# A change to a kernel

A Trainium2 kernel in raw Bass. Each change is traced through the code before it is run; then its result is given, and at the end why.

## The inputs

The reference program's inputs, by name, type and shape:

~~~text
L0_attn_x: float32 [2, 2048, 256]
L0_attn_W_q: float32 [256, 256]
L0_attn_W_k: float32 [256, 256]
L0_attn_W_v: float32 [256, 256]
L0_attn_W_o: float32 [256, 256]
L0_ffn_w_router: float32 [256, 16]
L0_ffn_w_fc: float32 [16, 256, 128]
L0_ffn_w_gate: float32 [16, 256, 128]
L0_ffn_w_proj: float32 [16, 128, 256]
L0_c: float32 [2, 256]
L0_wmod: float32 [256, 1536]
L1_attn_Wq: float32 [256, 256]
L1_attn_Wk: float32 [256, 256]
L1_attn_Wv: float32 [256, 256]
L1_attn_Wo: float32 [256, 256]
L1_ffn_W_qkv: float32 [256, 768]
L1_ffn_b_qkv: float32 [768]
L1_ffn_W_gate: float32 [256, 8]
L1_ffn_b_gate: float32 [8]
L1_ffn_W_experts: float32 [8, 256, 256]
L1_ffn_b_experts: float32 [8, 256]
L1_c: float32 [2, 256]
L1_wmod: float32 [256, 1536]
~~~

## The kernel

This version passes the check below. Parts that the changes do not touch are left out, as marked.

~~~python
from collections import namedtuple
from contextlib import ExitStack
import numpy as np
import concourse.bass as bass
from concourse import mybir
ALU = mybir.AluOpType
ACT = mybir.ActivationFunctionType
AX = mybir.AxisListType
F32 = mybir.dt.float32
BF16 = mybir.dt.bfloat16
F32R = mybir.dt.float32r
I32 = mybir.dt.int32
U32 = mybir.dt.uint32
ds = bass.ds
P = 128
B, T, D = 2, 2048, 256
NH, HD = 16, 16
NT = B * T // P
TPB = T // P
G = 512
TPG = G // P
GPB = T // G
KH = D // P
HG = 4
NHG = NH // HG
# ... lines 26 to 33 left out
PAIRS = 2
E0, CAP = 16, 256
SLOTS = E0 * B * CAP
# ... lines 37 to 82 left out
def ln_normalize(nc, dve, m, ln, n, tile, z_free):
# ... lines 84 to 88 left out
    for t in range(TPG):
        nc.vector.tensor_scalar(ln.z[:, t], m.x[:, ds(tile + t, 1)].rearrange("p a d -> p (a d)"),
                                ln.mv[:, t, 0:1], ln.rstd[:, t:t + 1], ALU.subtract, ALU.mult).then_inc(ln.z_ready, 1)
# ... lines 92 to 101 left out
def ln_shift(nc, act, m, ln, n, b, layer, which, h_free=lambda: None, slot=0):
# ... lines 103 to 119 left out
def split_vector_lo(nc, dve, sp, n, a):
    dve.wait_ge(sp.hi_ready, n * 4 + a + 1)
    nc.vector.tensor_tensor(sp.parts[:, a, 1], sp.whole[:, a], sp.parts[:, a, 0].bitcast(F32), ALU.subtract).then_inc(sp.lo_ready, 1)
# ... lines 123 to 138 left out
NB = GPB * NHG
LEAD = 8
MAXI = HG * TPG * 2
FIRST = MAXI + 2 * LEAD
CUTS = 32
NQ, NK, NSH = 16 * 6, 16 * 6, 16 * 2 * NSHIFT
def attention_inputs(ctx, nc, tag):
    sb, _, sem = allocators(ctx, nc, tag)
    return named(q=sb("q_sb", [P, QR, PAIRS, G], F32R), k=[sb("k_sb0", [P, PAIRS, T], F32R)],
                 part_max=sb("part_max", [P, 2, MAXI, 2]), row_max=sb("row_max", [P, HG * TPG]),
                 max_parts=sb("max_parts", [P, CUTS], F32R), max_cols=sb("max_cols", [P, CUTS]),
                 q_loaded=[sem(f"q_loaded{r}") for r in range(QR)], k_loaded=[sem(f"k_loaded{r}") for r in range(2)],
                 rows_set=sem("rows_set"), slot_ready=sem("slot_ready"), slot_taken=sem("slot_taken"),
                 rowmax_step=sem("rowmax_step"), cols_ready=sem("cols_ready"), cols_stored=sem("cols_stored"),
                 shift_stored=sem("shift_stored"))
def set_shift_rows(nc, k, ai):
    for half in range(2):
        row = half * HROWS + SHIFT0
        nc.gpsimd.memset(k[:].bitcast(F32)[row:row + NSHIFT], -1.0).then_inc(ai.rows_set, 1)
def maximum_parts(k):
    return k // (TPG * GPB), k // GPB % TPG, k % GPB
def first_maxima(nc, pe, ai, ps, beside=lambda k: None):
    pe.wait_ge(ai.rows_set, 2)
# ... lines 162 to 175 left out
def take_first_maxima(nc, dve, ai, ps, beside=lambda k: None):
# ... lines 177 to 182 left out
def row_maxima(nc, dve, ai, n, j, s, taken):
    if s == 0:
        dve.wait_ge(ai.slot_taken, taken)
        for half in range(2):
            parts = ai.part_max[:, j % 2, :, half].rearrange("p (a c) -> p a c", c=GPB)
            ins = nc.vector.reduce_max(ai.row_max[:, half * PAIRS * TPG:(half + 1) * PAIRS * TPG], parts, AX.X)
        ins.then_inc(ai.rowmax_step, 1)
    elif s == 1:
        dve.wait_ge(ai.rowmax_step, n * 3 + 1)
        nc.vector.tensor_copy(ai.max_parts[:, 0:CUTS // 2], ai.row_max[:]).then_inc(ai.rowmax_step, 1)
    elif s == 2:
        dve.wait_ge(ai.rowmax_step, n * 3 + 2)
        nc.vector.tensor_tensor(ai.max_parts[:, CUTS // 2:CUTS], ai.row_max[:], ai.max_parts[:, 0:CUTS // 2].bitcast(F32),
                                ALU.subtract).then_inc(ai.rowmax_step, 1)
    elif s == 3:
        dve.wait_ge(ai.rowmax_step, n * 3 + 3)
        if n > 0:
            dve.wait_ge(ai.shift_stored, NSH * n)
        nc.vector.transpose(ai.max_cols[:], ai.max_parts[:].bitcast(F32)).then_inc(ai.cols_ready, 1)
# ... lines 202 to 221 left out
def load_keys(eng, io, ai, k, it, g):
    k_hi, k_lo = heads_of(io.k_hi), heads_of(io.k_lo)
    for half in range(2):
        row = half * HROWS
        for row0, dram in ((0, k_hi), (HD, k_lo), (SHIFT0 + NSHIFT, k_hi)):
            src = dram[ds(it, 1), g, half].rearrange("a c p t -> (a c) p t")
            eng.dma_start(k[:].bitcast(F32)[row + row0:row + row0 + HD], src).then_inc(ai.k_loaded[g % 2], 16)
# ... lines 229 to 232 left out
        split_store(sync, io, sp, n, 1, q, paired=paired)
# ... lines 234 to 240 left out
def project_layer0(nc, m, io, ai):
    with ExitStack() as ctx:
# ... lines 243 to 272 left out
        zeros = whole[0:B * NH, 1].rearrange("p a n -> p (a n)")
# ... lines 274 to 315 left out
        def _(pool):
            nc.gpsimd.memset(zeros, 0.0).then_inc(no_shift_set, 1)
            pool.wait_ge(no_shift_set, 1)
            for part in range(NSHIFT):
                pool.dma_start(io.q_lo.rearrange("b h r t -> (b h) r t")[:, part], zeros).then_inc(no_shift_stored, 16)
            nc.gpsimd.memset(va[:].rearrange("p t (h c) -> p (t h) c", c=AUG)[:, :, HD:AUG], 1.0).then_inc(ones_set, 1)
# ... lines 322 to 324 left out
            pool.wait_ge(ai.rows_set, 2)
            with pool.Fori(0, PAIRS_OF) as i:
                for slot in range(2):
                    n = 2 * i + slot
                    for a in range(4):
                        pool.wait_ge(hi_ready, n * 4 + a + 1)
                        nc.gpsimd.tensor_tensor(parts[:, slot, a, 1], whole[:, slot, a], parts[:, slot, a, 0].bitcast(F32),
                                                ALU.subtract).then_inc(lo_ready[slot], 1)
            done = 0
            for layer in range(2):
                g, s = m.gates[:, layer].rearrange("p a b d -> p (a b d)"), gsign[:, layer]
                pool.wait_ge(rows_copied, layer + 1)
                nc.gpsimd.tensor_scalar(s, g, 0.0, 2.0, ALU.is_ge, ALU.mult).then_inc(gate_step, 1)
# ... lines 338 to 340 left out
                nc.gpsimd.tensor_tensor(g, g, s, ALU.mult).then_inc(gate_step, 1)
# ... lines 342 to 344 left out
                nc.gpsimd.tensor_tensor(g, g, s, ALU.mult).then_inc(gate_step, 1)
# ... lines 346 to 348 left out
        def _(dve):
# ... lines 350 to 356 left out
            nc.vector.tensor_tensor(cs[:], sg, cT[:].rearrange("p a b c -> p (a b c)"), ALU.mult).then_inc(silu_ready, 1)
# ... lines 358 to 364 left out
            with dve.Fori(0, PAIRS_OF) as i:
                for slot in range(2):
# ... lines 367 to 373 left out
                    for a in range(2):
                        dve.wait_ge(qk_ready, n * 4 + 2 * a + 2)
                        dve.wait_ge(whole_ready, n * 4 + 2 * a)
                        for r, (src, by) in enumerate(((0, c), (1, s), (0, s), (1, c))):
                            nc.vector.tensor_tensor(prod[:, r], qk_ps[:, 2 * a + src], by, ALU.mult).then_inc(prod_ready, 1)
                        dve.wait_ge(prod_ready, n * 8 + 4 * a + 4)
                        dve.wait_ge(lo_ready[slot], i * 4)
                        nc.vector.tensor_tensor(whole[:, slot, 2 * a], prod[:, 0], prod[:, 1], ALU.subtract).then_inc(whole_ready, 1)
# ... lines 382 to 397 left out
        def _(act):
# ... lines 399 to 413 left out
            with act.Fori(0, PAIRS_OF) as i:
                for slot in range(2):
# ... lines 416 to 422 left out
                    for pair in range(2):
                        act.wait_ge(v_ready, n * 2 + pair + 1)
                        dst = va[:, 2 * pair:2 * pair + 2].rearrange("p t (h c) -> p t h c", c=AUG)[:, :, :, 0:HD]
                        src = v_ps[:, 2 * pair:2 * pair + 2].rearrange("p t (h c) -> p t h c", c=HD)
# ... lines 427 to 433 left out
        def _(pe):
# ... lines 435 to 437 left out
            def gates(layer, v, b, kh):
                o, c0, k = (v * B + b) * D, (2, 5)[v] * D, (layer * KH + kh) * B + b
                return nc.tensor.matmul(gate_rows[:, o:o + D], cs[:, k:k + 1].broadcast_to([P, P]), wmod[:, kh, c0:c0 + D],
                                        start=(kh == 0), stop=(kh == KH - 1))
            def modulate(k):
# ... lines 443 to 451 left out
                elif 8 <= i < 16:
# ... lines 453 to 463 left out
                elif 8 <= i < 24:
# ... lines 465 to 490 left out
                    pe.wait_ge(v_copied, n * 2)
                    for t in range(TPG):
                        for kh in range(KH):
                            last = nc.tensor.matmul(v_ps[:, t], h[:, kh, t * P:(t + 1) * P], w_v[:, kh],
                                                    start=(kh == 0), stop=(kh == KH - 1))
                        if t % 2:
                            last.then_inc(v_ready, 1)
            pe.wait_ge(prod_ready, B * GPB * 8)
            first_maxima(nc, pe, ai, qk_ps, modulate)
NG = NHG
KT = TPB
SB = 3
PB = 3
STEP_TILES = 2
STEPS_G = KT // STEP_TILES
UNITS = 4 * STEP_TILES
# ... lines 507 to 514 stand in the diff
        sb, pb, sem = allocators(ctx, nc, tag)
        q_sb, k_sb = ai.q, [ai.k[0], sb("k_sb1", [P, PAIRS, T], F32R)]
        v_sb = sb("v_sb", [P, 2, TPB, VROW])
        probs = sb("probs", [P, PB, HG, G])
        part_max = ai.part_max[:].rearrange("p a k h -> p a (k h)")
        o_sb = sb("o_sb", [P, G // 32, 32])
        inv = sb("inv", [P, G // 32])
        o_div = sb("o_div", [P, 2, G // 32, HD])
        s_ps = pb("s_ps", [P, SB, G])
        max_ps = pb("max_ps", [P, MB, G])
        o_ps = pb("o_ps", [P, G])
        q_loaded, k_loaded = ai.q_loaded, ai.k_loaded
        v_loaded = [sem(f"v_loaded{r}") for r in range(2)]
        o_zeroed = sem("o_zeroed")
        s_ready, exp_done, pv_done = sem("s_ready"), sem("exp_done"), sem("pv_done")
        rows_set, shift_stored = ai.rows_set, ai.shift_stored
        unit_ready, units_taken = sem("unit_ready"), sem("units_taken")
        o_copied, inv_ready, o_ready = sem("o_copied"), sem("inv_ready"), sem("o_ready")
        o_stored, att_loaded = sem("o_stored"), sem("att_loaded")
        att_scaled, x_added, out_stored = sem("att_scaled"), sem("x_added"), sem("out_stored")
# ... lines 535 to 538 left out
        if zero_slots:
            zeros = sb("zeros", [P, ZEROS])
        if last:
            got = sb("got", [P, 2, TPG, D])
        got_in, got_step, moe_added = sem("got_in"), sem("got_step"), sem("moe_added")
        zero_ready, slots_zeroed = sem("zero_ready"), sem("slots_zeroed")
        NIT = B * NHG // NG
        assert NIT == B
        EXPS = KT * HG
        STEPS = NIT * NB
        PERIODS = (STEPS * MAXI - FIRST) * 2 // UNITS
        block = ctx.enter_context(nc.Block())
        def unit_of(n, w, i):
            k = STEP_TILES * 2 * w + 2 * LEAD + i // 2
            return n + 1 + k // MAXI, k % MAXI, 1 - i % 2
        def period_of(n, w):
            return n * STEPS_G + w
        def load_v(eng, it, g):
            eng.dma_start(v_sb[:, g % 2], io.v_rows[it, :, :, g * VROW:(g + 1) * VROW]).then_inc(v_loaded[g % 2], 16)
        att_rows = io.att_rows.rearrange("b (q k i) (g h c) -> b g h q i k c", q=GPB, i=32, g=NG, h=HG)
        def store_result(eng, n, it, j):
            rows = [att_rows[ds(it, 1), j // GPB, h, j % GPB].rearrange("a i k c -> (a i) k c") for h in range(HG)]
            eng.wait_ge(o_ready, n + 1)
            for h in reversed(range(HG)):
                eng.dma_start(rows[h], o_div[32 * h:32 * h + 32, j % 2]).then_inc(o_stored, 16)
        def load_result(eng, n, it, q):
            rows = io.att_rows[ds(it, 1), q * G:(q + 1) * G].rearrange("a (t p) d -> p (a t) d", p=P)
            dst = m.att[:, ds(it, 1), q * TPG:(q + 1) * TPG].rearrange("p a t d -> p (a t) d")
            eng.wait_ge(o_stored, (n + 1) * 16 * HG)
            eng.dma_start(dst, rows).then_inc(att_loaded, 16)
        def load_end(eng, r):
            rows = io.att_rows[NIT - 1, T - (2 - r) * E2 * P:T - (1 - r) * E2 * P].rearrange("(t p) d -> p t d", p=P)
            eng.wait_ge(o_stored, STEPS * 16 * HG)
            eng.dma_start(m.att[:, NIT - 1, TPB - (2 - r) * E2:TPB - (1 - r) * E2], rows).then_inc(end_loaded[r], 16)
# ... lines 573 to 579 left out
        def _(sync):
            load_v(sync, 0, 0)
            for it in range(NIT):
                for j in range(NB):
                    n = it * NB + j
                    if n > 0:
                        sync.wait_ge(exp_done, n * EXPS)
                    if n + 3 < STEPS:
                        load_queries(sync, io, ai, (n + 3) // NB, (n + 3) % NB)
                    if j % GPB == 0 and n + GPB < STEPS:
                        g = j // GPB + 1
                        load_keys(sync, io, ai, k_sb[g % 2], it + g // NG, g % NG)
                        if n > 0:
                            sync.wait_ge(pv_done, n * KT)
                        load_v(sync, it + g // NG, g % NG)
                    if n > 0:
                        store_result(sync, n - 1, (n - 1) // NB, (n - 1) % NB)
                    if n + 1 < STEPS:
                        store_shift(sync, io, ai, n + 1, (j + 1) % NB)
                    if last and n > 0 and (n - 1) % NB >= (NG - 1) * GPB:
                        load_result(sync, n - 1, (n - 1) // NB, (n - 1) % GPB)
            store_result(sync, STEPS - 1, NIT - 1, NB - 1)
            if last:
                load_end(sync, 0)
                store_end(sync, 0)
                sync.wait_ge(att_loaded, (NIT * GPB - 1) * 16)
            sync.wait_ge(o_stored, NIT * NB * 16 * HG)
            for r in range(QR):
                sync.wait_ge(q_loaded[r], NQ * (STEPS // QR))
            for g in range(2):
                sync.wait_ge(k_loaded[g], NK * (NIT * NG // 2))
                sync.wait_ge(v_loaded[g], 16 * (NIT * NG // 2))
# ... lines 612 to 663 stand in the diff
                p = period_of(n, w)
                if p >= PERIODS:
                    return
                g, k, half = unit_of(n, w, i)
                j, it = g % NB, g // NB
                if k == 0 and i % 2 == 0:
                    pe.wait_ge(q_loaded[j % QR], NQ * (it * (NB // QR) + j // QR + 1))
                    if j % GPB == 0:
                        hg = j // GPB
                        if hg == 1:
                            pe.wait_ge(rows_set, 4)
                        pe.wait_ge(k_loaded[hg % 2], NK * (it * (NG // 2) + hg // 2 + 1))
                behind, held = divmod(UNITS * p + i - MB, UNITS)
                if behind >= 0:
                    pe.wait_ge(units_taken, behind * len(TAKES) + TAKE_OF[held] + 1)
                pair, tile, part = maximum_parts(k)
                rows = slice(half * HROWS, half * HROWS + XROWS)
                nc.tensor.matmul(max_ps[:, i % MB], q_sb[rows, j % QR, pair, tile * P:(tile + 1) * P],
                                 k_sb[j // GPB % 2][rows, pair, part * G:(part + 1) * G], start=True, stop=True).then_inc(unit_ready, 1)
            def scores(n, j, u, h):
                c = n * EXPS + u * HG + h
                if u == 0 and h == 0:
                    pe.wait_ge(shift_stored, NSH * (n + 1))
                if c >= SB:
                    pe.wait_ge(exp_done, c - SB + 1)
                pair, rows = h // 2, slice(h % 2 * HROWS, h % 2 * HROWS + XROWS)
                nc.tensor.matmul(s_ps[:, c % SB], k_sb[j // GPB % 2][rows, pair, u * P:(u + 1) * P],
                                 q_sb[rows, j % QR, pair], start=True, stop=True).then_inc(s_ready, 1)
            def values(n, u, c0, c1):
                it, j = n // NB, n % NB
                if c0 == 0:
                    pe.wait_ge(exp_done, n * EXPS + (u + 1) * HG)
                    if u == 0:
                        if n > 0:
                            pe.wait_ge(o_copied, n)
                        if j % GPB == 0:
                            g = j // GPB
                            pe.wait_ge(v_loaded[g % 2], 16 * (it * (NG // 2) + g // 2 + 1))
                for h in range(HG):
                    last = nc.tensor.matmul(o_ps[32 * h:32 * h + AUG, c0:c1], v_sb[:, j // GPB % 2, u, h * AUG:(h + 1) * AUG],
                                            probs[:, (n * KT + u) % PB, h, c0:c1], start=(u == 0 and c0 == 0), stop=(u == KT - 1),
# ... lines 705 to 707 left out
            def products(n, w, first, count):
                for pair in range(first, first + count):
                    row, second = divmod(pair, 2)
                    c = 2 * row + second
                    u, h = STEP_TILES * w + c // HG, c % HG
                    if second:
                        maximum(n, w, c)
                        scores(n, n % NB, u, h)
                    else:
                        scores(n, n % NB, u, h)
                        maximum(n, w, c)
            pe.wait_ge(o_zeroed, 1)
            for n in range(STEPS):
                for w in range(STEPS_G):
                    if w == 0:
                        products(n, w, 0, 3)
                        if n > 0:
                            values(n - 1, KT - 1, 0, G)
# ... lines 726 to 729 left out
                    for r, (count, c0, c1) in enumerate(ROUNDS):
                        products(n, w, pair, count)
                        pair += count
                        values(n, STEP_TILES * w - (r < 2), c0, c1)
            values(STEPS - 1, KT - 1, 0, G)
        @block.scalar
        def _(act):
            def exps(n, u, h):
                c = n * EXPS + u * HG + h
                act.wait_ge(s_ready, c + 1)
                nc.scalar.activation(probs[:, (n * KT + u) % PB, h], s_ps[:, c % SB], ACT.Exp,
                                     scale=float(HD) ** -0.5).then_inc(exp_done, 1)
            for n in range(STEPS):
                for u in range(KT):
                    for h in range(HG):
                        if h == 0 and n * KT + u >= PB:
                            act.wait_ge(pv_done, n * KT + u - PB + 1)
                        exps(n, u, h)
            if last:
                load_end(act, 1)
                store_end(act, 1)
        @block.vector
        def _(dve):
            def take_units(n, w, t):
                p, units = period_of(n, w), TAKES[t]
                if p >= PERIODS:
                    return
                g, k, half = unit_of(n, w, units[0])
                first = 2 * k + half
                dst = part_max[:, g % 2, first:first + 1] if len(units) == 1 else part_max[:, g % 2, first:first + 4:3]
                banks = max_ps[:, units[0] % MB:units[0] % MB + len(units)]
                dve.wait_ge(unit_ready, UNITS * p + units[-1] + 1)
                nc.vector.reduce_max(dst, banks, AX.X).then_inc(units_taken, 1)
            def turn_result(n):
                dve.wait_ge(pv_done, (n + 1) * KT)
# ... lines 765 to 778 stand in the diff
                    for t in range(len(TAKES)):
                        take_units(n, w, t)
# ... lines 781 to 793 stand in the diff
                for r in range(2):
                    att, xs = m.att[:, NIT - 1, TPB - (2 - r) * E2:TPB - (1 - r) * E2], m.x[:, END0 + r * E2:END0 + (r + 1) * E2]
                    dve.wait_ge(end_loaded[r], 16)
                    nc.vector.tensor_tensor(att, att, gate, ALU.mult).then_inc(end_scaled, 1)
                    dve.wait_ge(end_scaled, r + 1)
                    nc.vector.tensor_tensor(xs, xs, att, ALU.add).then_inc(end_added, 1)
            dve.wait_ge(units_taken, PERIODS * len(TAKES))
def wo_buffers(ctx, nc, tag, aT_ps, y_ps):
    sb, _, sem = allocators(ctx, nc, tag)
    return named(
        a=sb("wo_a", [P, TPG, D]), aT=sb("wo_aT", [P, KH, G]), w=sb("wo_w", [P, KH, D]), w_gated=sb("wo_w_gated", [P, B, KH, D]),
        aT_ps=aT_ps, y_ps=y_ps, w_ready=sem("wo_w_ready"), a_ready=sem("wo_a_ready"), a_turned=sem("wo_a_turned"),
        aT_copied=sem("wo_aT_copied"), y_ready=sem("wo_y_ready"), x_added=sem("wo_x_added"))
def wo_turn(nc, pe, m, wo, t):
    for half in range(KH):
        last = nc.tensor.transpose(wo.aT_ps[:, half, t * P:(t + 1) * P], wo.a[:, t, half * P:(half + 1) * P], m.ident[:])
# ... lines 810 to 824 left out
def wo_vector(nc, dve, m, wo, n):
    for pair in range(2):
        dve.wait_ge(wo.y_ready, n * 2 + pair + 1)
        xs = m.x[:, ds(n * TPG + 2 * pair, 2)]
        nc.vector.tensor_tensor(xs, xs, wo.y_ps[:, 2 * pair:2 * pair + 2], ALU.add).then_inc(wo.x_added, 1)
# ... lines 830 to 840 left out
def route_vector(nc, dve, m, rt, n, logits_ps, bias=None):
# ... lines 842 to 848 left out
    wide = lambda a: a.unsqueeze(2).broadcast_to([P, TPG, E])
# ... lines 850 to 852 left out
    else:
        step(nc.vector.tensor_tensor(rt.p[:], logits_ps, bias.unsqueeze(1).broadcast_to([P, TPG, E]), ALU.add))
# ... lines 855 to 857 left out
    nc.vector.tensor_tensor(rt.logits[:], rt.p[:], wide(rt.mx[:]), ALU.subtract).then_inc(rt.shifted, 1)
# ... lines 859 to 863 left out
    step(nc.vector.tensor_tensor(rt.p[:], rt.e[:], wide(rt.tot[:]), ALU.mult))
# ... lines 865 to 875 left out
    for k in range(2):
        step(nc.vector.tensor_tensor(rt.hot[:, k], wide(rt.idx_f[:, :, k]),
                                     m.iota[:, 0:E].unsqueeze(1).broadcast_to([P, TPG, E]), ALU.is_equal))
    steps_done()
    assert done[0] == ROUTE_STEPS
def finish_layer0(nc, m, io):
    with ExitStack() as ctx:
        sb, pb, sem = allocators(ctx, nc, "post0")
        N, S = B * GPB, 2 * TPB
# ... lines 885 to 909 left out
        att = sb("att", [P, GPB, TPG, D])
# ... lines 911 to 926 left out
        def _(sync):
            def load_rows(b, q):
                sync.dma_start(att[:, q], io.att_rows[b, q * G:(q + 1) * G].rearrange("(t p) d -> p t d", p=P)).then_inc(att_in[q], 16)
# ... lines 930 to 963 left out
        def _(pool):
            nc.gpsimd.memset(ones[:], 1.0).then_inc(ones_set, 1)
            def put(b, s0, s1):
                for k, t in [divmod(s, TPB) for s in range(s0, s1)]:
                    nc.gpsimd.indirect_dma_start(
                        out=io.slot_rows, out_offset=bass.IndirectOffsetOnAxis(ap=put_at[:, b, k, t:t + 1], axis=0),
                        in_=m.z_all[:, b * TPB + t], in_offset=None,
                        bounds_check=SLOTS - 1, oob_is_err=False).then_inc(rows_put[b], 16)
# ... lines 972 to 986 left out
            for kh in range(KH):
                pool.wait_ge(next_hi, kh + 1)
                nc.gpsimd.tensor_tensor(m.next_wqk_lo[:, kh], m.next_w_qk[:, kh], m.next_wqk_hi[:, kh].bitcast(F32),
                                        ALU.subtract).then_inc(next_lo, 1)
            for r in range(RING):
                pool.wait_ge(item_stored[r], 16 * (E0 // RING))
            for n, got in enumerate((m.next_got, m.next_got2)):
                for t in range(TPG):
                    for k in range(2):
                        nc.gpsimd.indirect_dma_start(
                            out=got[:, t, k], out_offset=None, in_=io.slot_out[0:SLOTS // B],
                            in_offset=bass.IndirectOffsetOnAxis(ap=m.get_at[:, 0, k, n * TPG + t:n * TPG + t + 1], axis=0),
                            bounds_check=SLOTS // B - 1, oob_is_err=False).then_inc(next_rows, 16)
# ... lines 1000 to 1165 left out
        def _(dve):
# ... lines 1167 to 1172 left out
            def add(n):
                for pair in range(2):
                    dve.wait_ge(y_ready, n * 2 + pair + 1)
                    xs = m.x[:, n * TPG + 2 * pair:n * TPG + 2 * pair + 2]
                    nc.vector.tensor_tensor(xs, xs, y_ps[:, 2 * pair:2 * pair + 2], ALU.add).then_inc(x_added, 1)
# ... lines 1178 to 1185 left out
            def normalize(n):
# ... lines 1187 to 1189 left out
                for t in range(TPG):
                    nc.vector.tensor_scalar(m.z_all[:, n * TPG + t], m.x[:, n * TPG + t], mv[:, n, t, 0:1], rstd[:, n, t:t + 1],
                                            ALU.subtract, ALU.mult).then_inc(z_ready, 1)
            wide = lambda a: a.unsqueeze(2).broadcast_to([P, TPG, E0])
            def shift_logits(n):
# ... lines 1195 to 1198 left out
                nc.vector.tensor_tensor(logits[:, ts], probs[:, ts], wide(mx[:, ts]), ALU.subtract).then_inc(shifted, 1)
# ... lines 1200 to 1215 left out
            def positions(i, b, s0, s1):
# ... lines 1217 to 1219 left out
                nc.vector.tensor_tensor(place[:, at], upto_ps[:, at], hot[:, at], ALU.mult).then_inc(count_read, 1)
# ... lines 1221 to 1230 left out
                nc.vector.tensor_copy(m.get_at[:, b].rearrange("p k t -> p (k t)")[:, at], spot[:, 1, at]).then_inc(put_ready, 1)
                dve.wait_ge(put_ready, 2 * i + 2)
            dve.wait_ge(loaded, 32)
            for b in range(B):
                for kh in range(KH):
                    nc.vector.tensor_tensor(w_gated[:, b, kh], w[:, kh], m.gates[:, 0, 0, b], ALU.mult).then_inc(w_ready, 1)
# ... lines 1237 to 1255 left out
            def hidden(i):
# ... lines 1257 to 1259 left out
                nc.vector.tensor_tensor(hid[:, i % 2], act_gate[:, i % 2], gf_ps[:, i % 2, 1], ALU.mult).then_inc(hid_ready, 1)
            def scale(i):
# ... lines 1262 to 1266 left out
                nc.vector.tensor_tensor(y[:, r], out_ps[:, i % 2], gate, ALU.mult).then_inc(y_scaled, 1)
# ... lines 1268 to 1272 left out
def linear_attention(nc, m, io):
    with ExitStack() as ctx:
# ... lines 1275 to 1295 left out
        o_sb = sb("o_sb", [P, NHG, P])
        den = sb("den", [P, NH])
        got = m.next_got
# ... lines 1299 to 1305 left out
        s_ready, masked_ready, o_ready = sem("s_ready"), sem("masked_ready"), sem("o_ready")
# ... lines 1307 to 1317 left out
        def _(pool):
            nc.gpsimd.memset(va[:].rearrange("p r (h c) -> p (r h) c", c=AUG)[:, :, HD:AUG], 1.0).then_inc(ones_set, 1)
            def low_parts(n):
                for half in range(KH):
                    pool.wait_ge(h_hi_ready, n * KH + half + 1)
                    nc.gpsimd.tensor_tensor(h_lo[:, half], ln.hT[:, half], h_hi[:, half].bitcast(F32), ALU.subtract).then_inc(h_lo_ready, 1)
            for tile in range(2 * TPG, NT):
# ... lines 1325 to 1328 left out
                for k in range(2):
                    nc.gpsimd.indirect_dma_start(
                        out=got[:, t, k], out_offset=None, in_=io.slot_out,
                        in_offset=bass.IndirectOffsetOnAxis(ap=m.get_at[:, tile // TPB, k, tile % TPB:tile % TPB + 1], axis=0),
                        bounds_check=SLOTS - 1, oob_is_err=False).then_inc(rows_in[t], 16)
# ... lines 1334 to 1337 left out
        def _(pe):
# ... lines 1339 to 1391 left out
            def group(b, q, last_one=False):
                n = group_of(b, q)
                scores(n, 0)
                for t in range(TPG):
# ... lines 1396 to 1421 left out
                    values(c, t, 1).then_inc(o_ready, 1)
# ... lines 1423 to 1455 left out
        def _(act):
# ... lines 1457 to 1462 left out
            def copy_sums(c):
                act.wait_ge(o_ready, c + 1)
                act.wait_ge(o_turned, c)
                nc.scalar.activation(o_sb[:], o_ps[:], ACT.Copy).then_inc(o_copied, 1)
# ... lines 1467 to 1473 left out
            def copy_kv(c, t):
                act.wait_ge(kv_ready, c + 1)
                nc.scalar.activation(va[:, t % 2].rearrange("p (h c) -> p h c", c=AUG)[:, :, 0:HD],
                                     kv_ps[:, 0:D].rearrange("p (h c) -> p h c", c=HD), ACT.Copy).then_inc(v_copied, 1)
# ... lines 1478 to 1503 left out
        def _(dve):
            def add_rows(n, b, tile, k, got, first=False):
                for t in range(TPG):
# ... lines 1507 to 1513 left out
                    nc.vector.scalar_tensor_tensor(x, got[:, t, k], p, x, ALU.mult, ALU.add).then_inc(row_added, 1)
# ... lines 1515 to 1518 left out
            def divide(n, t):
                c = n * TPG + t
                heads = turned_sums(t).rearrange("p g (h c) -> p (g h) c", c=HW)
                dve.wait_ge(o_turned, c + 1)
                nc.vector.tensor_scalar(den[:], heads[:, :, HD], EPS_LIN, None, ALU.add).then_inc(den_step, 1)
                dve.wait_ge(den_step, c * 2 + 1)
                nc.vector.reciprocal(den[:], den[:]).then_inc(den_step, 1)
                dve.wait_ge(den_step, c * 2 + 2)
                if t == 0:
                    dve.wait_ge(wo.a_turned, n)
                nc.vector.tensor_tensor(wo.a[:, t].rearrange("p (h c) -> p h c", c=HD), heads[:, :, 0:HD],
                                        den[:].unsqueeze(2).broadcast_to([P, NH, HD]), ALU.mult).then_inc(wo.a_ready, 1)
            def group(b, q, last_one=False, ahead=True):
                n = group_of(b, q)
                _, tile = next_group(b, q)
                for t in range(TPG):
                    c = n * TPG + t
                    dve.wait_ge(s_ready, c + 1)
                    for part in range(2):
                        banks = slice(2 * part, 2 * part + 2)
                        nc.vector.tensor_tensor(masked[:, t % 2, banks].rearrange("p r e n -> p (r e) n"),
                                                qk_ps[:, banks].rearrange("p r (e n) -> p (r e) n", n=P),
                                                m.triu[:].unsqueeze(1).broadcast_to([P, NHH, P]), ALU.mult).then_inc(masked_ready, 1)
                    dve.wait_ge(st_ready, c + 1)
                    dve.wait_ge(st_added, b * (TPB + 1) + q * TPG + t + 1)
                    nc.vector.tensor_tensor(kv_new[:].rearrange("p a (h c) -> p a h c", c=AUG),
                                            st_ps.rearrange("p (a h c) -> p a h c", a=2, c=AUG),
                                            head_of[:].unsqueeze(1).unsqueeze(3).broadcast_to([P, 2, NHH, AUG]),
                                            ALU.mult).then_inc(st_masked, 1)
# ... lines 1548 to 1580 left out
            for b in range(B):
                for kh in range(KH):
                    nc.vector.tensor_tensor(wo.w_gated[:, b, kh], wo.w[:, kh], m.gates[:, 1, 0, b], ALU.mult).then_inc(wo.w_ready, 1)
            for b in range(B):
                if b:
                    dve.wait_ge(o_ready, b * TPB)
# ... lines 1587 to 1592 left out
TILES, ITEM = 40, 2
ITEMS_B = TILES // ITEM
ROWS_B = TILES * P
STEPS_E = 2 * TPB
BROWS = 128
def project_layer1_ffn(nc, m, io, ai):
    with ExitStack() as ctx:
        sb, pb, sem = allocators(ctx, nc, "ffn1")
        N, S = B * GPB, 2 * TPB
# ... lines 1602 to 1629 left out
        past, which_f, which = sb("past", [1, TILES, E1 - 1]), sb("which_f", [1, TILES]), sb("which", [1, B, TILES], I32)
# ... lines 1631 to 1648 left out
        def _(sync):
# ... lines 1650 to 1680 left out
            def store(i):
                sync.wait_ge(y_copied, i + 1)
                sync.dma_start(by_item(io.tile_out)[i], y[:, i % RING]).then_inc(item_stored[i % RING], 16)
# ... lines 1684 to 1696 left out
        def _(pool):
            nc.gpsimd.memset(va[:].rearrange("p t (h c) -> p (t h) c", c=AUG)[:, :, HD:AUG], 1.0).then_inc(ones_set, 1)
# ... lines 1699 to 1703 left out
            pool.wait_ge(ai.rows_set, 2)
            nc.gpsimd.memset(bias[:].bitcast(F32), 0.0).then_inc(bias_set, 1)
            nc.gpsimd.memset(ones_r[:].bitcast(F32), 1.0).then_inc(bias_set, 1)
            for b in range(B):
                pool.wait_ge(put_ready, b + 1)
                pool.wait_ge(z_ready, (b + 1) * TPB)
                for k in range(2):
                    for t in range(TPB):
                        nc.gpsimd.indirect_dma_start(
                            out=io.slot_rows, out_offset=bass.IndirectOffsetOnAxis(ap=m.get_at[:, b, k, t:t + 1], axis=0),
                            in_=z_all[:, b * TPB + t], in_offset=None,
                            bounds_check=B * ROWS_B - 1, oob_is_err=False).then_inc(rows_put[b], 16)
# ... lines 1716 to 1888 left out
        def _(dve):
# ... lines 1890 to 1903 left out
            def normalize(n):
# ... lines 1905 to 1907 left out
                for t in range(TPG):
                    nc.vector.tensor_scalar(z_all[:, n * TPG + t], m.x[:, n * TPG + t], mv[:, n, t, 0:1], rstd[:, n, t:t + 1],
                                            ALU.subtract, ALU.mult).then_inc(z_ready, 1)
            def take_logits(n):
                dve.wait_ge(logits_ready, n + 1)
                nc.vector.tensor_tensor(logits[:, n % GPB * TPG:(n % GPB + 1) * TPG], logits_ps,
                                        b_gate[:].unsqueeze(1).broadcast_to([P, TPG, E1]), ALU.add).then_inc(logits_taken, 1)
            wide = lambda a: a.unsqueeze(2).broadcast_to([P, TPB, E1])
            def lower_logits(b):
                dve.wait_ge(logits_taken, (b + 1) * GPB)
                step_done(nc.vector.reduce_max(mx[:], logits[:], AX.X))
                nc.vector.tensor_tensor(lowered[:], logits[:], wide(mx[:]), ALU.subtract).then_inc(lowered_ready, 1)
            def choose(b):
# ... lines 1921 to 1930 left out
                for k in range(2):
                    nc.vector.tensor_tensor(hot[:, b, k * TPB:(k + 1) * TPB], wide(idx_f[:, :, k]),
                                            m.iota[:, 0:E1].unsqueeze(1).broadcast_to([P, TPB, E1]), ALU.is_equal).then_inc(chosen_ready, 1)
# ... lines 1934 to 2016 left out
    m.top_p = sb("top_p", [P, B, 2, TPB])
    m.get_at = sb("get_at", [P, B, 2, TPB], I32)
# ... lines 2019 to 2026 left out
def build_program(nc, tensors, out):
    dram = lambda name, shape, dt=F32: nc.dram_tensor(name, shape, dt).ap()
    io = named(out=out, **tensors,
# ... lines 2030 to 2035 left out
               tile_out=dram("tile_out", [B * ROWS_B, D]))
    with ExitStack() as ctx:
# ... lines 2038 to 2048 left out
        with ExitStack() as layer:
            ai = attention_inputs(layer, nc, "att_in1")
            project_layer1_ffn(nc, m, io, ai)
            with nc.sbuf_tensor("att1", [P, B, TPB, D], F32) as att:
                m.att = att
                softmax_attention(nc, m, io, ai, "att_l1", last=True)
def host_layout(inputs):
# ... lines 2056 to 2062 left out
    out = {
# ... lines 2064 to 2070 left out
        "w_gate_fc": np.concatenate([f("L0_ffn_w_gate").reshape(E0, KH, P, HID), f("L0_ffn_w_fc").reshape(E0, KH, P, HID)],
                                    axis=3).transpose(0, 2, 1, 3),
# ... lines 2073 to 2105 left out
~~~

## The check

Each version is built for the chip and then run in the instruction-level simulator with its race detector on. The run must end, and the outputs must be finite and agree with the reference within bounds. A version can fail by a data race, a semaphore race, a deadlock, NaN or inf, wrong values, a read of memory that it has not written, or a refusal by the build. The simulator fills memory that was never written with NaN and refuses most reads of bytes that still belong to an earlier tile.

## Change 1, to the kernel above

~~~diff
--- before.py
+++ after.py
@@ -507,8 +507,9 @@
 MB = 4
 TAKES = ((0,), (1, 2), (3,), (4,), (5, 6), (7,))
 TAKE_OF = {i: t for t, units in enumerate(TAKES) for i in units}
-ROUNDS = ((3, 0, 320), (2, 320, 512), (3, 0, 512))
+ROUNDS = ((3, 0, 288), (2, 288, 512), (3, 0, 512))
 RESULT_STEP, ROWMAX_STEP = 1, LEAD // STEP_TILES
+DIVIDE_STEP, PARTS_STEP, ZERO_GROUP = RESULT_STEP + 1, ROWMAX_STEP, 1
 ZEROS = 2048
 def softmax_attention(nc, m, io, ai, tag, zero_slots=False, last=False):
     with ExitStack() as ctx:
@@ -612,52 +613,99 @@
             sync.wait_ge(shift_stored, NSH * STEPS)
         @block.gpsimd
         def _(pool):
-            set_shift_rows(nc, k_sb[1], ai)
-            if zero_slots:
-                pool.wait_ge(rows_set, 4)
-                nc.gpsimd.memset(zeros[:], 0.0).then_inc(zero_ready, 1)
-                pool.wait_ge(zero_ready, 1)
-                pool.wait_ge(exp_done, KT * HG)
+            def zero_rows(k):
                 flat = io.slot_rows.rearrange("(p n) d -> p (n d)", p=P)
-                for k in range(B * ROWS_B * D // P // ZEROS):
-                    pool.dma_start(flat[:, k * ZEROS:(k + 1) * ZEROS], zeros[:]).then_inc(slots_zeroed, 16)
-                pool.wait_ge(slots_zeroed, 16 * (B * ROWS_B * D // P // ZEROS))
-            if last:
-                pool.wait_ge(rows_set, 4)
-                for i in range(B * GPB):
-                    b, tile = i // GPB, i % GPB * TPG
-                    xs = m.x[:, i * TPG:(i + 1) * TPG]
-                    if i > 0:
-                        pool.wait_ge(moe_added, i)
-                    for k in range(2):
-                        for t in range(TPG):
-                            pool.wait_ge(exp_done, (2 * (2 * TPG * i + k * TPG + t) + 4) * HG)
-                            nc.gpsimd.indirect_dma_start(
-                                out=got[:, k, t], out_offset=None, in_=io.tile_out,
-                                in_offset=bass.IndirectOffsetOnAxis(ap=m.get_at[:, b, k, tile + t:tile + t + 1], axis=0),
-                                bounds_check=B * ROWS_B - 1, oob_is_err=False).then_inc(got_in, 16)
-                    pool.wait_ge(got_in, (i + 1) * 16 * 2 * TPG)
-                    share = m.top_p[:, b, :, tile:tile + TPG].unsqueeze(3).broadcast_to([P, 2, TPG, D])
-                    nc.gpsimd.tensor_tensor(got[:], got[:], share, ALU.mult).then_inc(got_step, 1)
-                    pool.wait_ge(got_step, i * 3 + 1)
+                pool.dma_start(flat[:, k * ZEROS:(k + 1) * ZEROS], zeros[:]).then_inc(slots_zeroed, 16)
+            def gather(i, s):
+                b, tile, k, t = i // GPB, i % GPB * TPG, s // TPG, s % TPG
+                if i > 0 and s == 0:
+                    pool.wait_ge(moe_added, i)
+                nc.gpsimd.indirect_dma_start(
+                    out=got[:, k, t], out_offset=None, in_=io.tile_out,
+                    in_offset=bass.IndirectOffsetOnAxis(ap=m.get_at[:, b, k, tile + t:tile + t + 1], axis=0),
+                    bounds_check=B * ROWS_B - 1, oob_is_err=False).then_inc(got_in, 16)
+            def add_experts(i, s):
+                b, tile = i // GPB, i % GPB * TPG
+                if s < 2:
+                    if s == 0:
+                        pool.wait_ge(got_in, (i + 1) * 16 * 2 * TPG)
+                    share = m.top_p[:, b, s, tile:tile + TPG].unsqueeze(2).broadcast_to([P, TPG, D])
+                    nc.gpsimd.tensor_tensor(got[:, s], got[:, s], share, ALU.mult).then_inc(got_step, 1)
+                elif s == 2:
+                    pool.wait_ge(got_step, i * 4 + 2)
                     nc.gpsimd.tensor_tensor(got[:, 0], got[:, 0], got[:, 1], ALU.add).then_inc(got_step, 1)
-                    pool.wait_ge(got_step, i * 3 + 2)
+                elif s == 3:
+                    pool.wait_ge(got_step, i * 4 + 3)
                     nc.gpsimd.tensor_tensor(got[:, 0], got[:, 0], m.gates[:, 1, 1, b].unsqueeze(1).broadcast_to([P, TPG, D]),
                                             ALU.mult).then_inc(got_step, 1)
-                    pool.wait_ge(got_step, i * 3 + 3)
+                else:
+                    pool.wait_ge(got_step, i * 4 + 4)
+                    xs = m.x[:, i * TPG:(i + 1) * TPG]
                     nc.gpsimd.tensor_tensor(xs, xs, got[:, 0], ALU.add).then_inc(moe_added, 1)
-                pool.wait_ge(moe_added, B * GPB)
-                out = io.out.rearrange("(t p) d -> p t d", p=P)
-                for i in range(B * GPB - 1):
-                    att, xs = m.att[:, i // GPB, i % GPB * TPG:(i % GPB + 1) * TPG], m.x[:, i * TPG:(i + 1) * TPG]
+            def add_result(i, s):
+                att, xs = m.att[:, i // GPB, i % GPB * TPG:(i % GPB + 1) * TPG], m.x[:, i * TPG:(i + 1) * TPG]
+                if s == 0:
                     gate = m.gates[:, 1, 1, i // GPB].unsqueeze(1).broadcast_to([P, TPG, D])
                     pool.wait_ge(att_loaded, (i + 1) * 16)
                     nc.gpsimd.tensor_tensor(att, att, gate, ALU.mult).then_inc(att_scaled, 1)
+                else:
+                    out = io.out.rearrange("(t p) d -> p t d", p=P)
                     pool.wait_ge(att_scaled, i + 1)
+                    pool.wait_ge(moe_added, B * GPB)
                     nc.gpsimd.tensor_tensor(xs, xs, att, ALU.add).then_inc(x_added, 1)
                     pool.wait_ge(x_added, i + 1)
                     pool.dma_start(out[:, i * TPG:(i + 1) * TPG], xs).then_inc(out_stored, 16)
-                pool.wait_ge(out_stored, 16 * (B * GPB - 1))
+            def divide(n):
+                pool.wait_ge(inv_ready, n + 1)
+                if n > 1:
+                    pool.wait_ge(o_stored, (n - 1) * 16 * HG)
+                nc.gpsimd.tensor_tensor(o_div[:, n % 2], o_sb[:, :, 0:HD], inv[:].unsqueeze(2).broadcast_to([P, G // 32, HD]),
+                                        ALU.mult).then_inc(o_ready, 1)
+            def split_maxima(n):
+                pool.wait_ge(ai.rowmax_step, n * 3 + 1)
+                nc.gpsimd.tensor_copy(ai.max_parts[:, 0:CUTS // 2], ai.row_max[:]).then_inc(ai.rowmax_step, 1)
+                pool.wait_ge(ai.rowmax_step, n * 3 + 2)
+                nc.gpsimd.tensor_tensor(ai.max_parts[:, CUTS // 2:CUTS], ai.row_max[:], ai.max_parts[:, 0:CUTS // 2].bitcast(F32),
+                                        ALU.subtract).then_inc(ai.rowmax_step, 1)
+            GATHERS, ADDS, ZERO_PARTS = 2 * TPG, 5, B * ROWS_B * D // P // ZEROS
+            RESULTS = B * GPB - 1
+            ADD_AT = [period_of(i // GPB * NB + (NG - 1) * GPB + i % GPB + 2, 1) for i in range(RESULTS)]
+            set_shift_rows(nc, k_sb[1], ai)
+            pool.wait_ge(rows_set, 4)
+            if zero_slots:
+                nc.gpsimd.memset(zeros[:], 0.0).then_inc(zero_ready, 1)
+                pool.wait_ge(zero_ready, 1)
+            for n in range(STEPS):
+                for w in range(STEPS_G):
+                    p = period_of(n, w)
+                    if n > 0 and w == DIVIDE_STEP:
+                        divide(n - 1)
+                    if n + 1 < STEPS and w == PARTS_STEP:
+                        split_maxima(n + 1)
+                    if zero_slots and n == ZERO_GROUP:
+                        for k in range(w * ZERO_PARTS // STEPS_G, (w + 1) * ZERO_PARTS // STEPS_G):
+                            pool.wait_ge(exp_done, (n * KT + w * STEP_TILES) * HG)
+                            zero_rows(k)
+                    if last and 1 <= p <= B * GPB * (GATHERS + ADDS):
+                        i, s = divmod(p - 1, GATHERS + ADDS)
+                        pool.wait_ge(exp_done, p * STEP_TILES * HG)
+                        if s < GATHERS:
+                            gather(i, s)
+                        else:
+                            add_experts(i, s - GATHERS)
+                    if last:
+                        for i in range(RESULTS):
+                            if p - ADD_AT[i] in (0, 1):
+                                add_result(i, p - ADD_AT[i])
+            divide(STEPS - 1)
+            if zero_slots:
+                pool.wait_ge(slots_zeroed, 16 * ZERO_PARTS)
+            if last:
+                for i in range(RESULTS):
+                    for s in range(2):
+                        if ADD_AT[i] + s >= STEPS * STEPS_G:
+                            add_result(i, s)
+                pool.wait_ge(out_stored, 16 * RESULTS)
         @block.tensor
         def _(pe):
             def maximum(n, w, i):
@@ -765,14 +813,11 @@
                 if n > 0:
                     dve.wait_ge(o_ready, n)
                 nc.vector.transpose(o_sb[:].rearrange("p k c -> p (k c)"), o_ps[:]).then_inc(o_copied, 1)
-            def divide(n, j):
+            def invert(n):
                 dve.wait_ge(o_copied, n + 1)
+                if n > 0:
+                    dve.wait_ge(o_ready, n)
                 nc.vector.reciprocal(inv[:], o_sb[:, :, HD]).then_inc(inv_ready, 1)
-                dve.wait_ge(inv_ready, n + 1)
-                if n > 1:
-                    dve.wait_ge(o_stored, (n - 1) * 16 * HG)
-                nc.vector.tensor_tensor(o_div[:, j % 2], o_sb[:, :, 0:HD], inv[:].unsqueeze(2).broadcast_to([P, G // 32, HD]),
-                                        ALU.mult).then_inc(o_ready, 1)
             nc.vector.memset(o_ps[:], 0.0).then_inc(o_zeroed, 1)
             for n in range(STEPS):
                 for w in range(STEPS_G):
@@ -781,13 +826,14 @@
                         if w == ROWMAX_STEP and t < 4 and n + 1 < STEPS:
                             if t == 0:
                                 dve.wait_ge(units_taken, period_of(n, LEAD // STEP_TILES) * len(TAKES))
-                            row_maxima(nc, dve, ai, n + 1, n + 1, t, FIRST)
+                            if t in (0, 3):
+                                row_maxima(nc, dve, ai, n + 1, n + 1, t, FIRST)
                         if n > 0 and w == 0 and t == 1:
                             turn_result(n - 1)
                         if n > 0 and w == RESULT_STEP and t == 1:
-                            divide(n - 1, n - 1)
+                            invert(n - 1)
             turn_result(STEPS - 1)
-            divide(STEPS - 1, NB - 1)
+            invert(STEPS - 1)
             if last:
                 gate = m.gates[:, 1, 1, NIT - 1].unsqueeze(1).broadcast_to([P, E2, D])
                 dve.wait_ge(moe_added, B * GPB)
~~~

### Trace

1. The diff, hunk by hunk.
 - Constants: `ROUNDS` splits the value columns at 288 instead of 320. New: `DIVIDE_STEP = 2`, `PARTS_STEP = 5`, `ZERO_GROUP = 1`.
 - gpsimd block: straight-line code becomes a loop over `STEPS` × `STEPS_G`. It covers `zeros`, `got`, `m.x`, `m.att` and `io.out`, and takes over `o_div` (from `o_sb`, `inv`) and `max_parts` (from `row_max`). `got_step` counts 4 per group instead of 3.
 - vector block: `divide` becomes `invert`; `row_maxima` is called only for s = 0 and 3.

 Numbers: NB = 16, STEPS = 32, STEPS_G = 8, EXPS = 64, MAXI = 32, FIRST = 48, PERIODS = 976·2/8 = 244.

2. `ROUNDS`. Counts stay 3, 2, 3. The columns 0:288 and 288:512 still tile 512, both inside the one bank of `o_ps`. Could the second half miss a start flag? `values(n, STEP_TILES * w - (r < 2), c0, c1)` gives odd u for the split rounds, and u = 0 comes only as the whole 0:512. Its `start` clears the bits over the bank in the written quadrant (the Trainium skill, PSUM). The `pv_done` lines are left out; nothing printed names 320.

3. Operands of the moved work. `o_sb`, `inv`, `o_div`, `row_max` and `max_parts` are all SBUF, so the ban on GpSimd touching PSUM is not met. Shapes: `o_sb[:, :, 0:HD]`, `inv` broadcast and `o_div[:, n % 2]` are each [128,16,16]. `max_parts` is F32R, and the printed `m.next_wqk_lo` and `parts[:, slot, a, 1]` are already gpsimd outputs of that pattern. If gpsimd's copy rounded to F32R differently from the vector engine's, the split point of the maximum would move. The shift is one number per query row, the same for all keys, so softmax cancels it. No dtype fault follows.

4. `divide` ordering. Trip n: vector transposes into `o_sb` (`o_copied` n+1), waits for that, and writes `inv` (`inv_ready` n+1). Pool waits `inv_ready` n+1, so both inputs are finished. Reuse: `turn_result(n+1)` waits `o_ready` ≥ n+1, and the new `if n > 0: dve.wait_ge(o_ready, n)` in `invert` guards `inv`. With n = 1, `invert(1)` needs `o_ready` 1, set by `divide(0)`. With that line `inv` does not race.

5. `o_div` reuse. `divide(n)` waits `o_stored` ≥ (n-1)·64, the count of stores 0..n-2; slot n%2 was last read by store n-2. Store n-1 may also be in flight, and the DMA page warns that increments of two DMAs sharing a semaphore can fill a count early. What the move alters: the store issue still hangs on `o_ready` n and the waiter still runs after `divide(n-1)`, so the set of increments able to meet the wait is identical; only the waiting engine differs. Any exposure is not introduced here, but stays as a small residue of doubt. The slot index agrees, since 16 is even and n%2 equals (n%16)%2; the final n = 31 uses slot 1, as `store_result` with j = 15 does.

6. `split_maxima`. For n = 1 the project phase leaves `rowmax_step` at 3 (its calls of the unchanged `row_maxima` are left out; the waits `n * 3 + 1` require it). Vector s=0 brings 4, pool copy 5, pool subtract 6, vector s=3 waits 6. `row_max` is overwritten next at n = 2 only after that s=3 wait, so pool's reads are done.

7. Does pool overwrite `max_parts` while vector's transpose of the previous maximum still reads it? Transpose n sits in group n-1. Its `cols_ready` feeds `store_shift`, and PE's `scores(n, ..)` waits `shift_stored` ≥ NSH·(n+1). The later `unit_ready` increments of group n are waited by `take_units`, which precede s=0 of n+1 on vector, whose `rowmax_step` pool awaits. The chain orders the read before the write (the store's own wait line is left out, but the data dependence through `max_cols` is its purpose). The vector queue is also strict FIFO (the Trainium skill, PSUM). No race.

8. Deadlock: vector stops at w = 4, t = 3 until pool reaches its w = 5 split. What may pool wait for first? Up to w = 4, `exp_done` ≥ (16n+8)·4, i.e. tiles u < 8. Those scores come from PE's w = 0..3, whose unit banks vector has already drained; exp at u = 7 needs `pv_done` 16n+5, and u = 4 is done in w = 2. In `w == PARTS_STEP` the split stands before the w = 5 `exp_done` waits. So pool reaches the split without vector moving.

9. Deadlock: pool's `divide(n-1)` at w = 2 needs `invert` at vector w = 1, t = 1, which needs `turn_result` at w = 0 and `pv_done` 16n. PE issues `values(n - 1, KT - 1, 0, G)` after only three product pairs. Vector's next `o_ready` wait is in group n+1, after pool's group n. Sync's `store_result(n-1)` and `store_shift(n+1)` need pool w = 2 and w = 5 of group n; neither needs a later pool step. No cycle.

10. The zeroing: ZERO_PARTS = 10240·256/128/2048 = 10. The cuts w·10//8 run 0,1,2,3,5,6,7,8,10, so every k from 0 to 9 occurs once. The earliest waits `exp_done` 64 (n = 1, w = 0), the old threshold. `zeros` is filled and `zero_ready` awaited before. The closing wait is 160.

11. Experts: 8 groups × 13 = 104 periods, p = 1..104, ending in group 13, w = 0. Gathers s = 0..7 map to k = s//4, t = s%4. s = 0 of group i waits `moe_added` i, which follows all readers of `got`. `got_in` waits (i+1)·128, the full total with no later gather issued. `got_step` at i = 0: two multiplies give 2, add awaits 2, gate awaits 3, final awaits 4; at i = 7 it starts at 28 and awaits 30, 31, 32. `share` is [128,4] widened to [128,4,256], matching `got[:, s]`.

12. Results. ADD_AT: groups 14,15,16,17,30,31,32 at w = 1, i.e. 113..137, 241, 249, 257. All come after 104, so `moe_added` 8 is reached in pool's own past. i = 6 exceeds 255 and is taken by the tail loop, both s, after `divide(31)`. Is i = 5 done once? 249 and 250 are both below 256, and the tail test excludes them.

13. Could pool stall for ever on `att_loaded`? For i at group n_i+2, w = 1, the load is in sync's trip n_i+1, behind `store_result(n_i)` (pool group n_i+1, w = 2) and `store_shift(n_i+2)` (pool group n_i+1, w = 5). Both are earlier pool work. Also load i+1 needs `o_ready` from `divide(n_i+1)`, which pool issues at w = 2, after this wait, so the count cannot be filled by it. For i = 6 the source is sync trip 31; `load_end` uses other semaphores.

14. The tail. Vector: `turn_result(31)` awaits `o_ready` 31 (`divide(30)`, pool group 31, w = 2), then `invert(31)`, then pool `divide(31)`; sync's last store awaits 32. Vector's end work touches only the last tiles of `m.x`, after `moe_added` 8; `add_result` stops at i = 6. The `out_stored` wait is 7·16.

15. Weighing. Nothing fails in the printed lines. The riskiest new access is pool's write of `max_parts` against vector's transpose, closed by `pool.wait_ge(ai.rowmax_step, n * 3 + 1)` together with the shift chain. The riskiest wait, vector at s=3 on pool, closes because pool's split precedes its w = 5 `exp_done` wait. The residue is left-out lines and the shared `o_stored` count. The forecast is a pass.

Verdict before the run: it passes the check (chance of passing: 86 in 100).

### Result

The version passed the check. It also gave the right result on a Trainium2 chip.

## Why change 1 passed

A near version failed with a data race:

~~~text
RaceCondition: Single-core race (core 0)
WRITE(att_l1_got) without proper synchronization with prior op READ(att_l1_got) which is Pool instruction #405, but this WRITE is only synchronized with Pool instructions through #404. The current op is SDMA packets on SWDGE queue 0 (qPoolDynamic) engines 0,1,2,3,4,5,6,7,8,9,10,11,12,13,14,15 (#212 on engine 0).
Prior Instruction I-31692 :  PL TensorTensor wait:S[att_l1_got_step]>=4 out=[dt.float32@all_x_res_set:[[8192, 128], [1, 1024]]] in=[dt.float32@all_x_res_set:[[8192, 128], [1, 1024]], dt.float32@att_l1_got_set:[[2048, 128], [1, 1024]]] op=AluOpType.add  update:S[att_l1_moe_added]++1
[cut]
~~~

From that version to this one:

~~~diff
--- before.py
+++ after.py
@@ -619,4 +619,6 @@
             def gather(i, s):
                 b, tile, k, t = i // GPB, i % GPB * TPG, s // TPG, s % TPG
+                if i > 0 and s == 0:
+                    pool.wait_ge(moe_added, i)
                 nc.gpsimd.indirect_dma_start(
                     out=got[:, k, t], out_offset=None, in_=io.tile_out,
~~~

One place easy to break was the reuse of `got`. In group i, `add_experts` ends with `nc.gpsimd.tensor_tensor(xs, xs, got[:, 0], ALU.add).then_inc(moe_added, 1)`, which reads `got[:, 0]`. One period later `gather(i + 1, 0)` starts an indirect DMA that writes `got[:, 0, 0]`. Both come from the Pool queue, but the bytes are moved by SDMA engines, so program order does not show that the add has finished reading. In this version `if i > 0 and s == 0: pool.wait_ge(moe_added, i)` holds the first gather until that add has completed. The group's later gathers follow it on the same queue.

The near version differs only by lacking those two lines. Its message names the pair: the prior read is the Pool add that waits `got_step` >= 4 and increments `moe_added`, which is the add of group 0, and the later write to `att_l1_got` is SDMA traffic of the Pool DMA queue, synchronized with Pool only through #404 while the add is #405. The remaining `exp_done` wait counts ScalarE work and says nothing of that add. That the write must be synchronized with the earlier read comes from the message; the DMA page states the same semaphore discipline for dependent DMAs.

The trace in hindsight. The forecast was right. Step 11 decided it: "s = 0 of group i waits `moe_added` i, which follows all readers of `got`", the very line the near version lacks. Its counts hold: 104 periods, `got_step` 28 then 30, 31, 32.

Step 1 is false in one number: `DIVIDE_STEP, PARTS_STEP, ZERO_GROUP = RESULT_STEP + 1, ROWMAX_STEP, 1` makes `PARTS_STEP` equal to `LEAD // STEP_TILES`, which is 4, not 5. Steps 8, 9, 13 and 15 repeat the error where they place pool's split at w = 5. The split stands at w = 4, ahead of that step's `exp_done` waits, so the last such wait before it is that of w = 3, `exp_done` ≥ (16n+6)·4, and their conclusions still hold.

Step 15 ranked "pool's write of `max_parts`" as the riskiest new access and did not name the `got` reuse; the near run shows that reuse failing without `pool.wait_ge(moe_added, i)`.

Steps 6 and 7 leaned on left-out lines, the project phase's `rowmax_step` count and the wait inside `store_shift`; the pass agrees with both. Step 3's F32R rounding and step 5's shared `o_stored` count drew no complaint from the checker; the one correct chip run does not prove that the early fill cannot occur.

To carry over. When a straight run of gathers and adds on Pool is cut into steps over a loop, check that the first gather of each round still waits for the completion semaphore of the last instruction that reads the buffer it overwrites.
